# A change to a kernel

A Trainium2 kernel in raw Bass for eight cores. Each change is traced through the code before it is run; then its result is given, and at the end why.

## The inputs

The reference program's inputs, by name, type and shape, before any split over the cores:

~~~text
x: float32 [8, 256, 128]
ctx_1024: float32 [8, 512, 128]
mask_BxS2_bk1: bool [8, 512]
L0_xattn_Wq: float32 [128, 128]
L0_xattn_bq: float32 [128]
L0_xattn_Wk: float32 [128, 128]
L0_xattn_bk: float32 [128]
L0_xattn_Wv: float32 [128, 128]
L0_xattn_bv: float32 [128]
L0_xattn_Wo: float32 [128, 128]
L0_xattn_bo: float32 [128]
L0_xattn_w1: float32 [64, 3]
L0_xattn_b1: float32 [64]
L0_xattn_w2: float32 [64, 64]
L0_xattn_b2: float32 [64]
L0_xattn_w3: float32 [1, 64]
L0_xattn_b3: float32 [1]
L0_ffn_rms_w: float32 [128]
L0_ffn_gate_w: float32 [8, 128]
L0_ffn_W1: float32 [8, 128, 512]
L0_ffn_b1: float32 [8, 512]
L0_ffn_W2: float32 [8, 512, 128]
L0_ffn_b2: float32 [8, 128]
L1_xattn_Wq: float32 [128, 512]
L1_xattn_Wkv: float32 [128, 1024]
L1_xattn_Wo: float32 [512, 128]
L1_xattn_ln_x_g: float32 [128]
L1_xattn_ln_x_b: float32 [128]
L1_xattn_ln_l_g: float32 [128]
L1_xattn_ln_l_b: float32 [128]
L1_xattn_ln_o_g: float32 [128]
L1_xattn_ln_o_b: float32 [128]
L1_ffn_router_w: float32 [128, 8]
L1_ffn_expert_bias: float32 [8]
L1_ffn_w1: float32 [8, 128, 128]
L1_ffn_w2: float32 [8, 128, 128]
L1_ffn_w3: float32 [8, 128, 128]
L1_ffn_sw1: float32 [128, 128]
L1_ffn_sw2: float32 [128, 128]
L1_ffn_sw3: float32 [128, 128]
~~~

## The kernel

This version passes the check below. Parts that the changes do not touch are left out, as marked.

~~~python
from contextlib import ExitStack
import numpy as np
import concourse.bass as bass
from concourse import mybir
F32 = mybir.dt.float32
F32R = mybir.dt.float32r
BF16 = mybir.dt.bfloat16
U8 = mybir.dt.uint8
I32 = mybir.dt.int32
ACT = mybir.ActivationFunctionType
ALU = mybir.AluOpType
AX = mybir.AxisListType
CORES = 8
P = 128
SQ, SK, D = 256, 512, 128
QT, KT = SQ // P, SK // P
H0, DK = 16, 8
SIDE = 4
QUADS = H0 // SIDE
WIDE = P // SIDE
KLOW, QLOW = (0, 0, 1), (0, 1, 0)
ROWS = len(KLOW) * DK
GROUPS = 2
GH = H0 // GROUPS
GQ = GH // SIDE
NROW = SIDE * GQ * QT
LAG = GH + 3
ALONE = H0 - LAG - 1
NE1ST, NE2 = 3, 10
H1, DH = 8, 64
INNER = H1 * DH
IC = INNER // P
NK1 = SK + SQ
KJ = NK1 // P
HALFK = NK1 // 2
E0, F0 = 8, 512
FC = F0 // P
E1 = 8
NE1 = E1 + 1
TH = 64
JOINED = {
    "first": (("X", QT * D), ("ident", P)),
    "keys": (("ctxT", SK), ("wkT", QUADS * P), ("bk", QUADS), ("bklow", QUADS), ("klow", 1)),
    "queries": (("wqT", QUADS * P), ("bq", QUADS), ("bqlow", QUADS), ("qlow", 1)),
    "values": (("CN", KT * D), ("wvT", D), ("bv", 1), ("gx", 1), ("bx", 1)),
    "consts": (("boB", D), ("woT", D), ("sel", SIDE), ("w1c", 3 * TH), ("w2T", TH), ("w3c", P), ("b1c", 1), ("b2c", 1), ("b3c", 1)),
    "late": (("rmsw", 1), ("gwT", E0), ("rank", E0), ("b1t", E0 * FC), ("b2t", D), ("gl", D), ("bl", D), ("gout", D), ("bout", D), ("rw", E1), ("biasB", E1)),
}
LN_EPS, RMS_EPS = 1e-5, 1e-6
C0 = 1.0 / DK ** 0.5
K_STEP, Q_STEP = {1: 0, 2: 3, 3: 6}, {1: 1, 2: 4, 3: 7}
K_BANK, Q_BANK = (0, 4, 7, 6), (3, 5, 4, 7)
CT_STEP, V_STEP = 2, 5
K1_BANK = (0, 1, 4, 5)
LOG_T_MIN, LOG_T_MAX = -2.302585092994046, 2.302585092994046
MASKED = 1e30
WARM = (11, 4, 4, 2, 4, 2, 2, 11, 7, 6, 0, 5, 2, 2, 2, 4)
E = 2.718281828459045
PASSES = ((0, 0), (1, 0), (0, 1))
class Steps:
    def __init__(self, eng, sem):
        self.eng, self.sem, self.n = eng, sem, 0
    def mark(self, ins):
        self.n += 1
        ins.then_inc(self.sem, 1)
    def wait(self, later=0):
        self.eng.wait_ge(self.sem, self.n - later)
    def done(self, ins):
        self.mark(ins)
        self.wait()
def product(nc, out, lhsT, rhs, before_low=None):
    for n, (i, j) in enumerate(PASSES):
        if j and before_low:
            before_low()
        mm = nc.tensor.matmul(out, lhsT(i), rhs(j), start=(n == 0), stop=(n == len(PASSES) - 1))
    return mm
def keep_busy(nc, t, n, bank):
    for _ in range(n):
        nc.tensor.matmul(t["ps"][:, bank, :], t["zeros"][:, 0:P], t["zeros"][:, :], start=True, stop=True)
def column(h):
    return (h // GH) * GH + (h % SIDE) * GQ + (h % GH) // SIDE
def values0_bank(k):
    return 7 if k == QUADS - 1 else 6
def s2_banks(g):
    return (4, 5) if g < ALONE else ((2, 3), (0, 1), (4, 5))[(g - ALONE) % 3]
def build(nc, dram, out):
    es = ExitStack()
    with es:
        t = tensors(nc, es)
        s = semaphores(nc, es)
        t["ps"] = es.enter_context(nc.psum_tensor("ps", [P, 8, 512], F32))
        with nc.Block() as block:
            @block.sync
            def _(sp):
                load_first(sp, nc, t, s, dram)
                load_weights(sp, nc, t, s, dram)
                move_pairs(sp, t, s)
                store(sp, nc, t, s, out)
            @block.gpsimd
            def _(pool):
                gpsimd_program(pool, nc, t, s, dram)
            @block.tensor
            def _(pe):
                attention0_tensor(pe, nc, t, s)
                experts0_tensor(pe, nc, t, s)
                attention1_tensor(pe, nc, t, s)
                experts1_tensor(pe, nc, t, s)
            @block.scalar
            def _(act):
                attention0_scalar(act, nc, t, s, dram)
                experts0_scalar(act, nc, t, s)
                attention1_scalar(act, nc, t, s)
                experts1_scalar(act, nc, t, s)
            @block.vector
            def _(dve):
                st = Steps(dve, s["dve_steps"])
                attention0_vector(dve, st, nc, t, s)
                experts0_vector(dve, st, nc, t, s)
                attention1_vector(dve, st, nc, t, s)
                experts1_vector(dve, st, nc, t, s)
def tensors(nc, es):
    t = {}
    def sb(name, shape, dt=F32):
        a = es.enter_context(nc.sbuf_tensor(name, shape, dt))
        t[name] = a
    def two(name, shape, dt=F32, n=2):
        t[name] = [es.enter_context(nc.sbuf_tensor(f"{name}{i}", shape, dt)) for i in range(n)]
    for name, parts in JOINED.items():
        sb(name, [P, sum(n for _, n in parts)])
        at = 0
# ... lines 131 to 151 left out
    sb("eps", [P, 2])
    sb("zeros", [P, 512], BF16)
    sb("front", [P, NK1 + 2 * SQ])
    t["GT"] = t["front"][0:E0, NK1 + SQ:NK1 + 2 * SQ]
# ... lines 156 to 161 left out
    sb("K1", [P, QUADS, SK], F32R)
    sb("V0", [P, KT, H0, WIDE])
    sb("prodsel", [P, H0])
    sb("e1all", [P, 4 * QT * SK])
# ... lines 166 to 168 left out
    after = 2 * FC * SQ
# ... lines 170 to 174 left out
    t["wkvraw"], t["wqraw"] = t["e2all"][:, 0:2 * INNER], t["e2all"][:, 2 * INNER:3 * INNER]
    two("minv", [P, SIDE, GQ, QT], n=GROUPS)
    two("bst", [P, GH * QT, 6], n=GROUPS)
    two("maxT", [NROW, P], F32R, n=GROUPS)
# ... lines 179 to 203 left out
    two("gwp", [P, E0], F32R)
    for n in ("L", "ex", "base", "key", "k1", "k2", "G"):
        sb(n, [P, QT, E0])
    for n in ("mx", "den", "kmx"):
# ... lines 208 to 238 left out
    t["upp"] = [[w[:, i * NE1 * D:(i + 1) * NE1 * D] for w in up] for i in range(2)]
    return t
def semaphores(nc, es):
    names = """
# ... lines 243 to 246 left out
    c_stats c_scales cn_ready ct_mm ct_out lv_ready
    s1_mm s1_min e1_ready e1_used max_mm max_out max_rows0 max_rows1 f_ready features m1_mm g1 m2_mm g2 m3_mm
    logt_ready invt_ready t_ready s2_mm e2_ready pv_mm ot0_out ot0_mm on_ready on_mm on_out wo0_mm x1_ready
    v1_mm v1_out k1_mm k1_high k1_low masked_ready wqkv_split
    x1_stats x1_root x1_scale xn1_ready xt1_mm xt1_high xt1_low gw_split l0_mm shifted0 exps0 gates0 gt_mm gt_out bias_mm
# ... lines 252 to 258 left out
    return {n: es.enter_context(nc.semaphore(n)) for n in names}
def load_first(sp, nc, t, s, dram):
    sp.dma_start(t["first"][:, :], dram["first"]).then_inc(s["first_loaded"], 16)
    sp.dma_start(t["values"][:, :], dram["values"]).then_inc(s["values_loaded"], 16)
    sp.dma_start(t["consts"][:, :], dram["consts"]).then_inc(s["consts_loaded"], 16)
    sp.dma_start(t["wqkvraw"], dram["wqkv"]).then_inc(s["wqkv_loaded"], 16)
def load_weights(sp, nc, t, s, dram):
# ... lines 266 to 271 left out
    for i in range(GROUPS):
        sp.wait_ge(s["max_out"], i + 1)
        row = t["Q1"][ROWS:ROWS + 1, i * GQ:(i + 1) * GQ, :].bitcast(F32)
        rows = bass.AP(row.tensor, row.offset, [[WIDE * row.ap[0][0], SIDE], [1, GQ * SQ]])
        sp.dma_start(rows, t["maxT"][i][:, :].bitcast(F32)).then_inc((s["max_rows0"], s["max_rows1"])[i], 16)
    sp.wait_ge(s["w1_split"], E0)
# ... lines 278 to 282 left out
def move(sp, dst, src, done):
    sp.dma_start(dst.bitcast(F32), src.bitcast(F32)).then_inc(done, 16)
def move_keys(sp, t, pairs, keys, low, done):
    a, b = slice(0, DH), slice(DH, P)
    move(sp, t["Kc"][1][b, pairs, keys], t["Kc"][0][b, pairs, keys], done)
    move(sp, t["Kc"][1][a, pairs, keys], low[b, :, :], done)
def move_keys_back(sp, t, pairs, keys, low, done):
    move(sp, t["Kc"][0][DH:P, pairs, keys], low[0:DH, :, :], done)
def move_pairs(sp, t, s):
# ... lines 292 to 297 left out
    for pairs, jobs, done in ((slice(1, 2), 2, s["pair1_moved"]), (slice(2, IC), 4, s["pairs_moved"])):
        sp.wait_ge(s["job_dve"], jobs)
        other = slice(pairs.start - 1, pairs.stop - 1)
        move_keys(sp, t, pairs, keys, t["Klow"][:, other, :], done)
        for half in (slice(0, DH), slice(DH, P)):
            move(sp, t["QB"][half, other, :], t["Qc"][0][DH:P, pairs, :], done)
        sp.wait_ge(done, 4 * 16)
        move_keys_back(sp, t, pairs, keys, t["Klow"][:, other, :], done)
        sp.wait_ge(s["qlow_ready"], 1)
        move(sp, t["Qc"][0][DH:P, pairs, :], t["Qc"][0][0:DH, pairs, :], done)
def store(sp, nc, t, s, out):
    sp.wait_ge(s["z_added"], NE1)
    sp.dma_start(out.rearrange("(t p) d -> p t d", p=P), t["X"][:, :, :]).then_inc(s["stored"], 16)
    sp.wait_ge(s["stored"], 16)
def root_scale(pool, st, nc, t, var, r1, out, eps, done):
    st.done(nc.gpsimd.tensor_scalar(r1, var, eps, None, ALU.add))
    nc.gpsimd.tensor_tensor(out, r1, t["mhalf"][:, 0:r1.shape[1]], ALU.pow).then_inc(done, 1)
    pool.wait_ge(done, 1)
def router_exps(pool, nc, t, shifted, done):
    pool.wait_ge(shifted, 1)
    nc.gpsimd.tensor_tensor(t["ex"][:, :, :], t["base"][:, :, :], t["ex"][:, :, :], ALU.pow).then_inc(done, 1)
    pool.wait_ge(done, 1)
def split_weights(pool, st, nc, raw, high, low):
    st.done(nc.gpsimd.tensor_copy(high, raw))
    return nc.gpsimd.tensor_tensor(low, raw, high.bitcast(F32), ALU.subtract)
def gpsimd_program(pool, nc, t, s, dram):
    st = Steps(pool, s["pool_steps"])
# ... lines 325 to 327 left out
    pool.wait_ge(s["eps_set"], 1)
    st.done(nc.gpsimd.memset(t["base"][:, :, :], E))
    st.done(nc.gpsimd.memset(t["V0"][:, :, :, DK:WIDE], 0.0))
    nc.gpsimd.memset(t["V0"][:, :, :, DK:DK + 1], 1.0).then_inc(s["v0_set"], 1)
    pool.wait_ge(s["v0_set"], 1)
    pool.wait_ge(s["c_stats"], 1)
    root_scale(pool, st, nc, t, t["cmv"][:, :, 1], t["cr1"][:, :], t["crstd"][:, :], LN_EPS, s["c_scales"])
    def low_parts(k):
        pool.wait_ge(s["k_whole"], k)
        nc.gpsimd.tensor_tensor(t["K1"][:, k, :], t["Kf"], t["Kh"][:, k, :].bitcast(F32), ALU.subtract).then_inc(s["k_ready"], 1)
        pool.wait_ge(s["k_ready"], k + 1)
        pool.wait_ge(s["q_whole"], k)
        nc.gpsimd.tensor_tensor(t["Q1"][:, k, :], t["Qf"], t["Qh"][:, k, :].bitcast(F32), ALU.subtract).then_inc(s["q_ready"], 1)
        pool.wait_ge(s["q_ready"], k + 1)
# ... lines 342 to 374 left out
    pool.wait_ge(s["qlow_zeroed"], 2)
def token_stats(dve, st, nc, src, stats, mv, tiles, done, last_ready=None):
    for i in range(tiles):
        if last_ready and i == tiles - 1:
            dve.wait_ge(*last_ready)
        st.mark(nc.vector.bn_stats(stats[:, i, :], src[:, i, :]))
    for i in range(tiles):
        st.wait(later=tiles - 1 - i)
        ins = nc.vector.bn_aggr(mv[:, i, :], stats[:, i, :])
    ins.then_inc(done, 1)
def normed(dve, nc, t, out, src, mv, rstd, tiles, scales, done):
    dve.wait_ge(scales, 1)
    for i in range(tiles):
        ins = nc.vector.tensor_scalar(out[:, i, :], src[:, i, :], mv[:, i, 0:1], rstd[:, i:i + 1], ALU.subtract, ALU.mult)
    ins.then_inc(done, 1)
def attention0_tensor(pe, nc, t, s):
    ps = t["ps"]
    def keys(k):
        if k == 0:
            pe.wait_ge(s["keys_loaded"], 16)
        if k == 3:
            pe.wait_ge(s["ct_out"], 1)
        nc.tensor.matmul(ps[:, K_BANK[k], :], t["wkT"][:, k * P:(k + 1) * P], t["ctxT"], start=True, stop=True).then_inc(s["k_mm"], 1)
    def queries(k):
        if k == 0:
            pe.wait_ge(s["queries_loaded"], 16)
            pe.wait_ge(s["xt_ready"], 1)
        if k >= 2:
            pe.wait_ge(s["k_whole"], k - 1)
        nc.tensor.matmul(ps[:, Q_BANK[k], 0:SQ], t["wqT"][:, k * P:(k + 1) * P], t["XnT"][:, :], start=True, stop=True).then_inc(s["q_mm"], 1)
    def values0():
        pe.wait_ge(s["values_loaded"], 16)
        pe.wait_ge(s["q_whole"], 1)
        for j in range(KT):
            mm = nc.tensor.matmul(ps[:, 5, j * P:(j + 1) * P], t["ctxT"][:, j * P:(j + 1) * P], t["wvT"], start=True, stop=True)
        mm.then_inc(s["v_mm"], 1)
    def context_transpose():
        pe.wait_ge(s["cn_ready"], 1)
        for j in range(KT):
            mm = nc.tensor.transpose(ps[:, 6, j * P:(j + 1) * P], t["CN"][:, j, :], t["ident"])
        mm.then_inc(s["ct_mm"], 1)
    def score1(h):
        base, quad = WIDE * (h % SIDE), h // SIDE
        if h % SIDE == 0:
            pe.wait_ge(s["k_ready"], quad + 1)
            pe.wait_ge(s["q_ready"], quad + 1)
        if h >= 2:
            pe.wait_ge(s["e1_ready"], h - 1)
        for q in range(QT):
            mm = nc.tensor.matmul(ps[:, 2 * (h % 2) + q, :], t["Q1"][base:base + ROWS, quad, q * P:(q + 1) * P],
                                  t["K1"][base:base + ROWS, quad, :], start=True, stop=True)
        mm.then_inc(s["s1_mm"], 1)
    def maxima_transpose(i):
        pe.wait_ge(s["s1_min"], (i + 1) * GH)
        pe.wait_ge(s["q_whole"], QUADS - 1)
        nc.tensor.transpose(ps[0:NROW, 7, 0:P], t["minv"][i][:, :, :, :].rearrange("p a b c -> p (a b c)"),
                            t["ident"][:, :]).then_inc(s["max_mm"], 1)
    def temperature1(i):
        pe.wait_ge(s["features"], 1)
        pe.wait_ge(s["max_out"], i + 1)
        o = ps[0:TH, 7, P:P + GH]
        fmin = t["minv"][i][:, :, :, :].rearrange("p a b q -> p (a b) q")
        fvar = t["fvar"][i][:, :].rearrange("p (u q) -> p u q", q=QT)
        nc.tensor.matmul(o, t["w1c"][:, 0, :], t["prodsel"][:, i * GH:(i + 1) * GH], start=True, stop=False)
        for q in range(QT):
            nc.tensor.matmul(o, t["w1c"][:, 1, :], fmin[:, :, q], start=False, stop=False)
        pe.wait_ge(s["f_ready"], i + 1)
        for q in range(QT):
            mm = nc.tensor.matmul(o, t["w1c"][:, 2, :], fvar[:, :, q], start=False, stop=(q == QT - 1))
        mm.then_inc(s["m1_mm"], 1)
    def temperature2(i):
        pe.wait_ge(s["g1"], i + 1)
        nc.tensor.matmul(ps[0:TH, 7, P + 32:P + 32 + GH], t["w2T"][:, :], t["h1"][:, :], start=True, stop=True).then_inc(s["m2_mm"], 1)
    def temperature3(i):
        pe.wait_ge(s["g2"], i + 1)
        nc.tensor.matmul(ps[:, 7, P + 64:P + 64 + GH], t["w3c"][:, :], t["h2"][:, :], start=True, stop=True).then_inc(s["m3_mm"], 1)
    def score2_free(g):
        b = s2_banks(g)[0]
        if g % GH == 0:
            pe.wait_ge((s["max_rows0"], s["max_rows1"])[g // GH], 16)
        before = [x for x in range(g) if s2_banks(x)[0] == b]
        if before:
            pe.wait_ge(s["e2_ready"], before[-1] + 1)
        else:
            pe.wait_ge(s["e1_ready"], H0 if b < 4 else 1)
            pe.wait_ge(s["v_out"], 1)
    def score2_tile(g, j):
        base, quad, b = WIDE * (g % SIDE), g // SIDE, s2_banks(g)[0]
        return nc.tensor.matmul(ps[:, b + j // 2, (j % 2) * SQ:(j % 2 + 1) * SQ],
                                t["K1"][base:base + ROWS + 1, quad, j * P:(j + 1) * P],
                                t["Q1"][base:base + ROWS + 1, quad, :], start=True, stop=True)
    def score2(g):
        score2_free(g)
        for j in range(KT):
            mm = score2_tile(g, j)
        mm.then_inc(s["s2_mm"], 1)
    def score2_pair(g):
        score2_free(g)
        score2_free(g + 1)
        for j in range(KT):
            for x in (g, g + 1):
                mm = score2_tile(x, j)
                if j == KT - 1:
                    mm.then_inc(s["s2_mm"], 1)
    def values(k, tiles=range(KT)):
        if tiles[0] == 0:
            pe.wait_ge(s["e2_ready"], SIDE * (k + 1))
            if k == 0:
                pe.wait_ge(s["v_out"], 1)
                pe.wait_ge(s["k_whole"], QUADS - 1)
            elif k < QUADS - 1:
                pe.wait_ge(s["ot0_out"], k)
            else:
                pe.wait_ge(s["v1_out"], NV1)
        for j in tiles:
            for g in range(SIDE):
                h = SIDE * k + g
                mm = nc.tensor.matmul(ps[g * WIDE:(g + 1) * WIDE, values0_bank(k), 0:SQ], t["V0"][:, j, h, :], t["e2"][h % NE2][:, j, :],
                                      start=(j == 0), stop=(j == KT - 1))
        if tiles[-1] == KT - 1:
            mm.then_inc(s["pv_mm"], 1)
    def output_transposes(k):
        if k == 0:
            pe.wait_ge(s["e2_ready"], max(g for g in range(H0) if s2_banks(g)[0] == 2) + 1)
        pe.wait_ge(s["ot0_out"], k + 1)
        for q in range(QT):
            mm = nc.tensor.transpose(ps[:, 2 + q, k * P:(k + 1) * P], t["OT0"][:, k, q * P:(q + 1) * P], t["ident"][:, :])
        if k == QUADS - 1:
            mm.then_inc(s["ot0_mm"], 1)
    def values1(j):
        if j == 0:
            pe.wait_ge(s["logt_ready"], GROUPS)
        else:
            pe.wait_ge(s["v1_out"], j)
        context_values1(pe, nc, t, s, j)
    def keys1(m):
        pe.wait_ge(s["e2_ready"], H0)
        pe.wait_ge(s["wqkv_split"], 3)
        product(nc, ps[:, K1_BANK[m], :], lambda p: t["wkvp"][p][:, m * P:(m + 1) * P], lambda p: t["LTp"][p][:, 0:SK]).then_inc(s["k1_mm"], 1)
    def warm(h):
        if h == CT_STEP + 1:
            pe.wait_ge(s["ct_out"], 1)
        if h == V_STEP + 1:
            pe.wait_ge(s["v_out"], 1)
        if h == V_STEP + 3:
            pe.wait_ge(s["k_whole"], QUADS - 1)
        bank = 7 if h <= CT_STEP else 6 if h <= V_STEP or h > V_STEP + 2 else 5
        keep_busy(nc, t, WARM[h], bank)
    pe.wait_ge(s["zeros_set"], 1)
    keep_busy(nc, t, 16, 1)
    pe.wait_ge(s["first_loaded"], 16)
    keep_busy(nc, t, 6, 1)
    pe.wait_ge(s["xn_ready"], 1)
    for i in range(QT):
        mm = nc.tensor.transpose(ps[:, 2, i * P:(i + 1) * P], t["Xn"][:, i, :], t["ident"])
    mm.then_inc(s["xt_mm"], 1)
    keys(0)
    queries(0)
    keep_busy(nc, t, 4, 1)
    score1(0)
    score1(1)
    for h in range(H0):
        if 1 <= h and h + 1 < H0 and h != GH + 3:
            score1(h + 1)
        for k in range(1, QUADS):
            if h == K_STEP[k]:
                keys(k)
            if h == Q_STEP[k]:
                queries(k)
        if h == CT_STEP:
            context_transpose()
        if h == V_STEP:
            values0()
        if h == GH + 1:
            maxima_transpose(0)
        if h == GH + 2:
            temperature1(0)
            score1(h + 2)
            keep_busy(nc, t, 3, 6)
            temperature2(0)
            keep_busy(nc, t, 2, 6)
            temperature3(0)
        if LAG <= h < H0 - 1:
            if h > LAG:
                keep_busy(nc, t, 7 if h == LAG + 1 else 3, 6)
            score2(h - LAG)
        warm(h)
    g = ALONE
    maxima_transpose(1)
    values(0, range(1))
    temperature1(1)
    score2_pair(g)
    values(0, range(1, 2))
    temperature2(1)
    values(0, range(2, KT))
    temperature3(1)
    score2(g + 2)
    values1(0)
    score2(g + 3)
    pe.wait_ge(s["ot0_out"], 1)
    keep_busy(nc, t, 6, 6)
    for k in range(1, QUADS - 1):
        score2_pair(g + 4 * k)
        if k == 1:
            values1(1)
        else:
            pe.wait_ge(s["ot0_out"], k)
            keep_busy(nc, t, 3, 6)
        values(k, range(1))
        score2_pair(g + 4 * k + 2)
        values(k, range(1, KT))
    for k in range(QUADS - 1):
        output_transposes(k)
    values(QUADS - 1)
    keys1(0)
    output_transposes(QUADS - 1)
    keys1(1)
    pe.wait_ge(s["on_ready"], 1)
    for q in range(QT):
        mm = nc.tensor.transpose(ps[:, 7, q * P:(q + 1) * P], t["On"][:, q, :], t["ident"][:, :])
    mm.then_inc(s["on_mm"], 1)
    for q in range(QT):
        nc.tensor.matmul(ps[:, 2 + q, 0:P], t["bv"].to_broadcast([P, P]), t["woT"][:, :], start=True, stop=False)
    pe.wait_ge(s["on_out"], 1)
    for q in range(QT):
        mm = nc.tensor.matmul(ps[:, 2 + q, 0:P], t["OnT"][:, q * P:(q + 1) * P], t["woT"][:, :], start=False, stop=True)
    mm.then_inc(s["wo0_mm"], 1)
    keys1(2)
    keys1(3)
NV1 = 2
def context_values1(pe, nc, t, s, j):
    if j == 0:
        pe.wait_ge(s["lv_ready"], 1)
        pe.wait_ge(s["wqkv_split"], 1)
    product(nc, t["ps"][:, v1_bank(j), :], lambda p: t["LTp"][p][:, j * P:(j + 1) * P],
            lambda p: t["wkvp"][p][:, INNER:2 * INNER]).then_inc(s["v1_mm"], 1)
def v1_bank(j):
    return 7 if j < NV1 else j
def load_table(nc, t, function, n):
    nc.scalar.activation(t["unused"][:, n:n + 1], t["eps"][:, 0:1], function)
def root(act, nc, t, out, var, stats, done, scale=1.0, eps=0):
    act.wait_ge(stats, 1)
    nc.scalar.activation(out[:, :], var, ACT.Sqrt, scale=scale, bias=t["eps"][:, eps:eps + 1]).then_inc(done, 1)
def inverse_root(dve, nc, out, r, rooted, done):
    dve.wait_ge(rooted, 1)
    nc.vector.reciprocal(out[:, :], r[:, :]).then_inc(done, 1)
def attention0_scalar(act, nc, t, s, dram):
    ps = t["ps"]
    act.dma_start(t["keys"][:, :], dram["keys"]).then_inc(s["keys_loaded"], 16)
    act.dma_start(t["queries"][:, :], dram["queries"]).then_inc(s["queries_loaded"], 16)
    def high_keys(k):
        act.wait_ge(s["k_mm"], k + 1)
        nc.scalar.activation(t["Kh"][:, k, :], ps[:, K_BANK[k], :], ACT.Identity, scale=t["klow"],
                             bias=t["bklow"][:, k:k + 1]).then_inc(s["k_high"], 1)
        if k:
            if k > 1:
                act.wait_ge(s["k_ready"], k)
            nc.scalar.activation(t["Kf"], ps[:, K_BANK[k], :], ACT.Identity, bias=t["bk"][:, k:k + 1],
                                 accum_out=t["ksum"][:, k:k + 1]).then_inc(s["k_whole"], 1)
    def high_queries(k):
        act.wait_ge(s["q_mm"], k + 1)
        nc.scalar.activation(t["Qh"][:, k, :], ps[:, Q_BANK[k], 0:SQ], ACT.Identity, scale=t["qlow"],
                             bias=t["bqlow"][:, k:k + 1]).then_inc(s["q_high"], 1)
        if k:
            if k > 1:
                act.wait_ge(s["q_ready"], k)
            nc.scalar.activation(t["Qf"], ps[:, Q_BANK[k], 0:SQ], ACT.Identity, bias=t["bq"][:, k:k + 1],
                                 accum_out=t["qsum"][:, k:k + 1]).then_inc(s["q_whole"], 1)
# ... lines 643 to 652 left out
    def exps1(h):
        act.wait_ge(s["s1_min"], h + 1)
        if h >= NE1ST:
            act.wait_ge(s["e1_used"], h - NE1ST + 1)
        for q in range(QT):
            a = nc.scalar.activation(t["e1"][h % NE1ST][:, q, :], ps[:, 2 * (h % 2) + q, :], ACT.Exp, scale=-1.0,
                                     bias=t["minv"][h // GH][:, h % SIDE, h % GH // SIDE, q:q + 1])
        a.then_inc(s["e1_ready"], 1)
    def exps2(g):
        act.wait_ge(s["s2_mm"], g + 1)
        if g % GH == 0:
            act.wait_ge(s["t_ready"], g // GH + 1)
        if g == 0:
            act.wait_ge(s["wqkv_split"], 3)
        if g == H0 - LAG:
            act.wait_ge(s["e1_used"], H0)
        if g == NE2 - 1:
            act.wait_ge(s["w1_split"], E0)
        if g >= NE2:
            act.wait_ge(s["pv_mm"], (g - NE2) // SIDE + 1)
        b, c = s2_banks(g)[0], column(g)
        nc.scalar.activation(t["e2"][g % NE2][:, :, :].rearrange("p j q -> p (j q)"),
                             ps[:, b:b + 2, :].rearrange("p a b -> p (a b)"), ACT.Exp,
                             scale=t["tscale"][:, c:c + 1]).then_inc(s["e2_ready"], 1)
    def maxima_rows(i):
        act.wait_ge(s["max_mm"], i + 1)
        nc.scalar.copy(t["maxT"][i][:, :], ps[0:NROW, 7, 0:P]).then_inc(s["max_out"], 1)
    def temperature(i):
        act.wait_ge(s["m1_mm"], i + 1)
        nc.scalar.activation(t["h1"][:, :], ps[0:TH, 7, P:P + GH], ACT.Gelu, bias=t["b1c"][:, :]).then_inc(s["g1"], 1)
        act.wait_ge(s["m2_mm"], i + 1)
        nc.scalar.activation(t["h2"][:, :], ps[0:TH, 7, P + 32:P + 32 + GH], ACT.Gelu, bias=t["b2c"][:, :]).then_inc(s["g2"], 1)
    def inverse(i):
        act.wait_ge(s["logt_ready"], i + 1)
        nc.scalar.activation(t["invt"][:, :], t["logt"][:, :], ACT.Exp, scale=-1.0).then_inc(s["invt_ready"], 1)
    def high_keys1(m):
        act.wait_ge(s["k1_mm"], m + 1)
        nc.scalar.copy(t["Kc"][0][:, m, 0:SK], ps[:, K1_BANK[m], :]).then_inc(s["k1_high"], 1)
    for h in range(H0):
        exps1(h)
        for k in range(1, QUADS):
            if h == K_STEP[k]:
                high_keys(k)
            if h == Q_STEP[k]:
                high_queries(k)
        if h == V_STEP:
            act.wait_ge(s["v0_set"], 1)
            act.wait_ge(s["v_mm"], 1)
            nc.scalar.copy(t["V0"][:, :, :, 0:DK], ps[:, 5, :].rearrange("p (j h d) -> p j h d", j=KT, h=H0)).then_inc(s["v_out"], 1)
        if h == CT_STEP:
            act.wait_ge(s["values_loaded"], 16)
            act.wait_ge(s["ct_mm"], 1)
# ... lines 705 to 707 left out
        if h == GH + 2:
            temperature(0)
        if h == LAG:
            inverse(0)
        if h > LAG:
            exps2(h - LAG - 1)
        if h == H0 - 1:
            maxima_rows(1)
    load_table(nc, t, ACT.Gelu, 2)
    temperature(1)
    load_table(nc, t, ACT.Exp, 3)
    for g in range(H0 - LAG - 1, H0):
        exps2(g)
        if g == H0 - LAG:
            inverse(1)
    load_table(nc, t, ACT.Sqrt, 4)
# ... lines 724 to 731 left out
def attention0_vector(dve, st, nc, t, s):
    ps = t["ps"]
    def keys0():
        dve.wait_ge(s["k_high"], 1)
        nc.vector.scalar_tensor_tensor(t["K1"][:, 0, :], ps[:, K_BANK[0], :], t["bk"][:, 0:1], t["Kh"][:, 0, :].bitcast(F32),
                                       ALU.add, ALU.subtract, t["ksum"][:, 0:1]).then_inc(s["k_ready"], 1)
    def queries0():
        dve.wait_ge(s["q_high"], 1)
        nc.vector.scalar_tensor_tensor(t["Q1"][:, 0, :], ps[:, Q_BANK[0], 0:SQ], t["bq"][:, 0:1], t["Qh"][:, 0, :].bitcast(F32),
                                       ALU.add, ALU.subtract, t["qsum"][:, 0:1]).then_inc(s["q_ready"], 1)
    nc.vector.memset(t["zeros"][:, :], 0.0).then_inc(s["zeros_set"], 1)
    dve.wait_ge(s["first_loaded"], 16)
    token_stats(dve, st, nc, t["X"], t["stats"], t["mv"], QT, s["x_stats"])
# ... lines 745 to 747 left out
    dve.wait_ge(s["queries_loaded"], 16)
    nc.vector.tensor_scalar(t["bqs"], t["bqs"], -C0, None, ALU.mult).then_inc(s["bq_ready"], 1)
    dve.wait_ge(s["values_loaded"], 16)
    token_stats(dve, st, nc, t["CN"], t["cstats"], t["cmv"], KT, s["c_stats"])
# ... lines 752 to 756 left out
    def constants():
        dve.wait_ge(s["consts_loaded"], 16)
        dve.wait_ge(s["xn_ready"], 1)
        st.mark(nc.vector.tensor_tensor(t["X"][:, :, :], t["X"][:, :, :],
                                        t["boB"].rearrange("p (a d) -> p a d", a=1).to_broadcast([P, QT, D]), ALU.add))
        for f, c in enumerate((-1.0 / (SQ * SK), -1.0 / SQ, 1.0 / (SQ * (SK - 1.0) * (SK / 2) ** 2))):
            st.mark(nc.vector.tensor_scalar(t["w1c"][:, f, :], t["w1c"][:, f, :], c, None, ALU.mult))
    def features():
        dve.wait_ge(s["k_ready"], QUADS)
        dve.wait_ge(s["q_ready"], QUADS)
        st.done(nc.vector.tensor_tensor(t["ksum"][:, :], t["ksum"][:, :], t["qsum"][:, :], ALU.mult))
        for i in range(GROUPS):
            ins = nc.vector.tensor_tensor(
                t["prodsel"][:, i * GH:(i + 1) * GH].rearrange("p (g k) -> p g k", g=SIDE),
                t["sel"].rearrange("p (g a) -> p g a", a=1).to_broadcast([P, SIDE, GQ]),
                t["ksum"][:, i * GQ:(i + 1) * GQ].rearrange("p (a k) -> p a k", a=1).to_broadcast([P, SIDE, GQ]), ALU.mult)
        ins.then_inc(s["features"], 1)
    def row_min(h):
        dve.wait_ge(s["s1_mm"], h + 1)
        nc.vector.tensor_reduce(t["minv"][h // GH][:, h % SIDE, h % GH // SIDE, :], ps[:, 2 * (h % 2):2 * (h % 2) + QT, :], AX.X,
                                ALU.min).then_inc(s["s1_min"], 1)
# ... lines 778 to 792 left out
    def temperature_log(i):
        dve.wait_ge(s["m3_mm"], i + 1)
        st.done(nc.vector.tensor_scalar(t["logt"][:, :], ps[:, 7, P + 64:P + 64 + GH], t["b3c"][:, :], LOG_T_MIN, ALU.add, ALU.max))
        nc.vector.tensor_scalar(t["logt"][:, :], t["logt"][:, :], LOG_T_MAX, None, ALU.min).then_inc(s["logt_ready"], 1)
    def temperature_scale(i):
        dve.wait_ge(s["invt_ready"], i + 1)
        nc.vector.tensor_scalar(t["tscale"][:, i * GH:(i + 1) * GH], t["invt"][:, :], -0.5 / C0, None,
                                ALU.mult).then_inc(s["t_ready"], 1)
# ... lines 801 to 819 left out
    def output_copy(k):
        dve.wait_ge(s["pv_mm"], k + 1)
        nc.vector.tensor_copy(t["OT0"][:, k, :], ps[:, values0_bank(k), 0:SQ]).then_inc(s["ot0_out"], 1)
    def values1_out(j):
        dve.wait_ge(s["v1_mm"], j + 1)
        nc.vector.tensor_copy(t["V1"][:, j, :, :], ps[:, v1_bank(j), :].rearrange("p (h d) -> p h d", h=H1)).then_inc(s["v1_out"], 1)
# ... lines 826 to 843 left out
    ps = t["ps"]
# ... lines 845 to 847 left out
        mm = nc.tensor.transpose(ps[:, 7, i * P:(i + 1) * P], t["Xn"][:, i, :], t["ident"][:, :])
# ... lines 849 to 852 left out
    def low():
        pe.wait_ge(s["xt1_low"], 1)
    def up(e):
        pe.wait_ge(s["w1_split"], e + 1)
        if e >= 2:
            pe.wait_ge(s["h_out"], (e - 1) * FC)
        for f in range(FC):
            mm = product(nc, ps[:, 2 * (e % 2) + f // 2, (f % 2) * SQ:(f % 2 + 1) * SQ], lambda p: t["W1p"][p][:, e, f * P:(f + 1) * P],
                         lambda p: t["XnTp"][p][:, :], low if e == 0 and f == 0 else None)
            if f % 2:
                mm.then_inc(s["h_mm"], 1)
    def down(e):
        pe.wait_ge(s["down0a_loaded"] if e < E0 // 2 else s["down0b_loaded"], 16)
        pe.wait_ge(s["h_out"], (e + 1) * FC)
        if e == 0:
            pe.wait_ge(s["k1_low"], IC)
        if e >= 2:
            pe.wait_ge(s["y_added"], e - 1)
        for i in range(QT):
            for f in range(FC):
                mm = nc.tensor.matmul(ps[:, 4 + e % 2, i * P:(i + 1) * P], t["hT"][(e % 2) * FC + f][:, i * P:(i + 1) * P],
                                      t["W2"][:, e, f, :], start=(f == 0), stop=(f == FC - 1))
        mm.then_inc(s["y_mm"], 1)
# ... lines 876 to 878 left out
        mm = product(nc, ps[:, 6, i * E0:(i + 1) * E0], lambda p: t["XnTp"][p][:, i * P:(i + 1) * P], lambda p: t["gwp"][p][:, :])
# ... lines 880 to 895 left out
    ps = t["ps"]
# ... lines 897 to 909 left out
def over_experts(a):
    return a[:, :].rearrange("p (t a) -> p t a", a=1).to_broadcast([P, QT, E0])
def over_tiles(a):
    return a[:, :].rearrange("p (a e) -> p a e", a=1).to_broadcast([P, QT, E0])
def first_of_max(st, nc, t, dst, src):
    st.done(nc.vector.tensor_reduce(t["mx"][:, :], src[:, :, :], AX.X, ALU.max))
    st.done(nc.vector.tensor_tensor(t["key"][:, :, :], src[:, :, :], over_experts(t["mx"]), ALU.is_equal))
    st.done(nc.vector.tensor_tensor(t["key"][:, :, :], t["key"][:, :, :], over_tiles(t["rank"]), ALU.mult))
    st.done(nc.vector.tensor_reduce(t["kmx"][:, :], t["key"][:, :, :], AX.X, ALU.max))
    st.done(nc.vector.tensor_tensor(dst[:, :, :], t["key"][:, :, :], over_experts(t["kmx"]), ALU.is_equal))
def router_weights(dve, st, nc, w, wp, done):
    st.done(nc.vector.tensor_copy(wp[0][:, :], w[:, :]))
    nc.vector.tensor_tensor(wp[1][:, :], w[:, :], wp[0][:, :].bitcast(F32), ALU.subtract).then_inc(done, 1)
def experts0_vector(dve, st, nc, t, s):
    ps = t["ps"]
    dve.wait_ge(s["x1_ready"], 1)
    token_stats(dve, st, nc, t["X"], t["stats"], t["mv"], QT, s["x1_stats"])
    def low_keys1(m):
        dve.wait_ge(s["k1_high"], m + 1)
        low = t["Klowc"][:, m - 1, :] if m else t["Kc"][1][:, 0, 0:SK]
        nc.vector.tensor_tensor(low, ps[:, K1_BANK[m], :], t["Kc"][0][:, m, 0:SK].bitcast(F32), ALU.subtract).then_inc(s["k1_low"], 1)
# ... lines 931 to 974 left out
def own_half(r):
    return slice(r * DH, (r + 1) * DH)
def other_half(r):
    return own_half(1 - r)
JOBS = (("Q", 0, 4), ("K", 0, 1), ("Q", 2, 6), ("K", 2, 7), ("V", 0, 6))
EARLY = 3
VALUES_UNIT = 1
UNITS = H1 * QT
def values1_bank(c):
    return 0 if c == IC - 1 else 6
def project_bank(c):
    return 1 if c == IC - 1 else 6
def job_view(t, n):
    kind, m, bank = JOBS[n]
    src = t["ps"][:, bank, :].rearrange("p (c q) -> p c q", c=2)
    if kind == "Q":
        return (src, *(t["Qc"][p][:, m:m + 2, :] for p in range(2)))
    return (src, t["Kc"][0][:, m:m + 2, SK:NK1], t["Klow"][:, m - 1:m + 1, :] if m else None)
def attention1_tensor(pe, nc, t, s):
    ps = t["ps"]
# ... lines 995 to 1000 left out
        mm = nc.tensor.transpose(ps[:, 7, i * P:(i + 1) * P], t["Xn"][:, i, :], t["ident"][:, :])
# ... lines 1002 to 1005 left out
    def low():
        pe.wait_ge(s["lat_low"], 1)
    def job(n):
        kind, m, bank = JOBS[n]
        if kind == "V":
            pe.wait_ge(s["job_act"], n)
            pe.wait_ge(s["job_dve"], n)
        for a in range(2):
            half = ps[:, bank, a * SQ:(a + 1) * SQ]
            if kind == "Q":
                mm = product(nc, half, lambda p: t["wqp"][p][:, (m + a) * P:(m + a + 1) * P], lambda p: t["LTp"][p][:, SK:NK1],
                             low if n == 0 and a == 0 else None)
            elif kind == "K":
                mm = product(nc, half, lambda p: t["wkvp"][p][:, (m + a) * P:(m + a + 1) * P], lambda p: t["LTp"][p][:, SK:NK1])
            else:
                mm = product(nc, ps[:, bank + a, :], lambda p: t["LTp"][p][:, SK + a * P:SK + (a + 1) * P],
                             lambda p: t["wkvp"][p][:, INNER:2 * INNER])
        mm.then_inc(s["job_mm"], 1)
    def low_keys():
        pe.wait_ge(s["job_dve"], 2)
# ... lines 1026 to 1052 left out
    def transposes(u):
        pe.wait_ge(s["e_ready"], u + 1)
        if u:
            pe.wait_ge(s["et_dve"], u)
            pe.wait_ge(s["et_act"], u)
        else:
            pe.wait_ge(s["qlow_ready"], 1)
        for j in range(KJ):
            mm = nc.tensor.transpose(ps[:, 4 + j // 3, (j % 3) * P:(j % 3 + 1) * P], t["eA"][u % 2][:, j // 3, (j % 3) * P:(j % 3 + 1) * P],
                                     t["ident"][:, :])
            if j % 3 == 2:
                mm.then_inc(s["et_mm"], 1)
    def values(c, part):
        if part == 0:
            pe.wait_ge(s["et_dve"], 4 * (c + 1))
            pe.wait_ge(s["et_act"], 4 * (c + 1))
            if c == 0:
                pe.wait_ge(s["job_act"], len(JOBS))
                pe.wait_ge(s["job_dve"], len(JOBS))
            if c == IC - 1:
                pe.wait_ge(s["s_min"], UNITS)
            elif c:
                pe.wait_ge(s["y_added1"], c)
        n = KJ * 2 // 3
        for i in range(part * n, (part + 1) * n):
            j, r = i // 2, i % 2
            mm = nc.tensor.matmul(ps[r * DH:(r + 1) * DH, values1_bank(c), 0:SQ], t["V1"][:, j, 2 * c + r, :], t["eT"][c % 2][:, j, r, :],
                                  start=(j == 0), stop=(j == KJ - 1))
        if part == 2:
            mm.then_inc(s["pv1_mm"], 1)
    def project(c):
        if c == 0:
            pe.wait_ge(s["wod_loaded"], 16)
        pe.wait_ge(s["ot_out"], c + 1)
        for r in range(2):
            for q in range(QT):
                mm = nc.tensor.matmul(ps[:, project_bank(c) + r, (QT + q) * P:(QT + q + 1) * P], t["OT"][c % 2][r * DH:(r + 1) * DH, q * P:(q + 1) * P],
                                      t["wo"][r * DH:(r + 1) * DH, c, :], start=True, stop=True)
            mm.then_inc(s["wo1_mm"], 1)
    for n in range(EARLY):
# ... lines 1093 to 1096 left out
    for u in range(UNITS):
# ... lines 1098 to 1102 left out
        if u == VALUES_UNIT:
            job(EARLY + 1)
        if u >= 4 and u % 4 and u < UNITS - 1:
            values(u // 4 - 1, u % 4 - 1)
        if u >= 8 and u % 4 == 0:
            project(u // 4 - 2)
    project(IC - 2)
# ... lines 1110 to 1112 left out
def attention1_scalar(act, nc, t, s):
    ps = t["ps"]
# ... lines 1115 to 1123 left out
    def job(n):
        kind, m, bank = JOBS[n]
        act.wait_ge(s["job_mm"], n + 1)
        if kind == "V":
            ins = nc.scalar.copy(t["V1"][:, KT, :, :], ps[:, bank, :].rearrange("p (h d) -> p h d", h=H1))
        else:
            src, high, _ = job_view(t, n)
            ins = nc.scalar.activation(high, src, ACT.Copy, scale=-1.0 / DH if kind == "Q" else 1.0)
        ins.then_inc(s["job_act"], 1)
    def exps(u):
        act.wait_ge(s["s_min"], u + 1)
        e = t["eA"][u % 2]
        nc.scalar.activation(e, e, ACT.Exp, scale=-1.0, bias=t["mn"][:, u % 2:u % 2 + 1],
                             accum_out=t["den1"][:, u:u + 1]).then_inc(s["e_ready"], 1)
    def output_copy(c):
        act.wait_ge(s["pv1_mm"], c + 1)
        if c >= 2:
            act.wait_ge(s["wo1_mm"], 2 * (c - 1))
        nc.scalar.copy(t["OT"][c % 2], ps[:, values1_bank(c), 0:SQ]).then_inc(s["ot_out"], 1)
# ... lines 1143 to 1148 left out
    for u in range(UNITS):
        c, r, q = u // 4, u // QT % 2, u % QT
        if u >= 8 and u % 4 == 0:
            output_copy(c - 2)
        if u == UNITS - 1:
# ... lines 1154 to 1165 left out
def attention1_vector(dve, st, nc, t, s):
    ps = t["ps"]
# ... lines 1168 to 1180 left out
    def job(n):
        kind, m, bank = JOBS[n]
        if kind == "V":
            dve.wait_ge(s["job_mm"], n + 1)
            ins = nc.vector.tensor_copy(t["V1"][:, KT + 1, :, :], ps[:, bank + 1, :].rearrange("p (h d) -> p h d", h=H1))
        else:
            dve.wait_ge(s["job_act"], n + 1)
            src, high, low = job_view(t, n)
            if kind == "Q" and m == 0:
                ins = nc.vector.scalar_tensor_tensor(low[:, 0, :], src[:, 0, :], -1.0 / DH, high[:, 0, :].bitcast(F32), ALU.mult, ALU.subtract)
            elif kind == "Q":
                ins = low_queries(src, high, slice(0, 2), slice(m - 1, m + 1))
            elif m:
                ins = nc.vector.tensor_tensor(low, src, high.bitcast(F32), ALU.subtract)
            else:
                for c, low in ((0, t["Kc"][1][:, 0, SK:NK1]), (1, t["Klow"][:, 0, :])):
                    ins = nc.vector.tensor_tensor(low, src[:, c, :], high[:, c, :].bitcast(F32), ALU.subtract)
        ins.then_inc(s["job_dve"], 1)
    def low_queries(src, high, pairs, places):
        for r in range(2):
            half = own_half(r)
            ins = nc.vector.scalar_tensor_tensor(t["Qlow"][r][half, places, :], src[half, pairs, :], -1.0 / DH,
                                                 high[half, pairs, :].bitcast(F32), ALU.mult, ALU.subtract)
        return ins
    def second_pair():
        src, high, _ = job_view(t, 0)
        low_queries(src, high, slice(1, 2), slice(0, 1)).then_inc(s["qlow_ready"], 1)
    def row_min(u):
        dve.wait_ge(s["s_mm"], u + 1)
        if u >= 2:
            dve.wait_ge(s["et_mm"], 2 * (u - 1))
        nc.vector.tensor_tensor_reduce(t["eA"][u % 2], ps[:, 2 * (u % 2):2 * (u % 2) + 2, 0:HALFK], t["masked"], 1.0, 3e38, ALU.add,
                                       ALU.min, t["mn"][:, u % 2:u % 2 + 1]).then_inc(s["s_min"], 1)
    def inverse_sums(c):
        dve.wait_ge(s["e_ready"], 4 * (c + 1))
        st.done(nc.vector.reciprocal(t["rz1"][:, 4 * c:4 * c + 4], t["den1"][:, 4 * c:4 * c + 4]))
    def add_heads(c):
        for r in range(2):
            dve.wait_ge(s["wo1_mm"], 2 * c + r + 1)
            for q in range(QT):
                u = 4 * c + r * QT + q
                part, scale = ps[:, project_bank(c) + r, (QT + q) * P:(QT + q + 1) * P], t["rz1"][:, u:u + 1]
                if u < QT:
                    ins = nc.vector.tensor_scalar(t["y"][:, q, :], part, scale, None, ALU.mult)
                else:
                    if r == 0 and q:
                        dve.wait_ge(s["y_added1"], c)
                    else:
                        st.wait(later=r)
                    ins = nc.vector.scalar_tensor_tensor(t["y"][:, q, :], part, scale, t["y"][:, q, :], ALU.mult, ALU.add)
                if r and q:
                    ins.then_inc(s["y_added1"], 1)
                else:
                    st.mark(ins)
    dve.wait_ge(s["masked_ready"], 1)
    dve.wait_ge(s["kc_moved"], 3 * 16)
    for n in range(EARLY - 1):
        job(n)
    second_pair()
    row_min(0)
    job(EARLY - 1)
    row_min(1)
    job(EARLY)
    for u in range(UNITS):
        c, r, q = u // 4, u // QT % 2, u % QT
        dve.wait_ge(s["et_mm"], 2 * u + 1)
        if c >= 2:
            dve.wait_ge(s["pv1_mm"], c - 1)
        nc.vector.tensor_copy(t["eT"][c % 2][:, 0:3, r, q * P:(q + 1) * P], ps[:, 4, 0:3 * P].rearrange("p (j q) -> p j q", q=P)).then_inc(s["et_dve"], 1)
        if u + 2 < UNITS:
            row_min(u + 2)
        if u == VALUES_UNIT:
            job(EARLY + 1)
        if u >= 8 and u % 4 == 0:
            inverse_sums(c - 2)
            add_heads(c - 2)
        if u == UNITS - 2:
            st.done(nc.vector.tensor_tensor(t["X"][:, :, :], t["X"][:, :, :],
                                            t["bout"][:, :].rearrange("p (a d) -> p a d", a=1).to_broadcast([P, QT, D]), ALU.add))
            inverse_sums(IC - 2)
    inverse_sums(IC - 1)
    for c in range(IC - 2, IC):
        add_heads(c)
    st.wait()
    token_stats(dve, st, nc, t["y"], t["ystats"], t["ymv"], QT, s["y_stats"], last_ready=(s["y_added1"], IC))
    dve.wait_ge(s["y_stats"], 1)
# ... lines 1267 to 1276 left out
PLACE = [E1, *range(E1)]
NHID, NSILU = 4, 3
DOWN1_BANKS = (4, 5, 7, 6)
def down1_bank(e):
    return DOWN1_BANKS[e % len(DOWN1_BANKS)]
def up1(t, i, p, e):
    return t["upp"][i][p][:, PLACE[e] * D:(PLACE[e] + 1) * D]
def experts1_tensor(pe, nc, t, s):
    ps = t["ps"]
    keep_busy(nc, t, 26, 3)
    pe.wait_ge(s["xn3_ready"], 1)
    for i in range(QT):
        mm = nc.tensor.transpose(ps[:, 7, i * P:(i + 1) * P], t["Xn"][:, i, :], t["ident"][:, :])
    mm.then_inc(s["xt3_mm"], 1)
    keep_busy(nc, t, 3, 3)
    pe.wait_ge(s["up1_split"], 2)
    pe.wait_ge(s["wod_loaded"], 16)
    pe.wait_ge(s["rw_split"], 1)
    pe.wait_ge(s["xt3_high"], 1)
    def router():
        pe.wait_ge(s["xt3_low"], 1)
        for i in range(QT):
            mm = product(nc, ps[:, 6, i * E1:(i + 1) * E1], lambda p: t["XnTp"][p][:, i * P:(i + 1) * P], lambda p: t["rwp"][p][:, :])
        mm.then_inc(s["l1_mm"], 1)
    def up(e):
        if e >= NHID:
            pe.wait_ge(s["hid_ready"], e - NHID + 1)
        for i in range(2):
            mm = product(nc, ps[:, e % NHID, i * SQ:(i + 1) * SQ], lambda p: up1(t, i, p, e), lambda p: t["XnTp"][p][:, :],
                         before_low=router if e + i == 0 else None)
        mm.then_inc(s["u_mm"], 1)
    def down(e):
        pe.wait_ge(s["hid_ready"], e + 1)
        if e == DOWN1_BANKS.index(6):
            pe.wait_ge(s["shifted1"], 1)
        if e >= len(DOWN1_BANKS):
            pe.wait_ge(s["z_added"], e - len(DOWN1_BANKS) + 1)
        for i in range(QT):
            mm = nc.tensor.matmul(ps[:, down1_bank(e), i * P:(i + 1) * P], t["hid"][e % NHID][:, i * P:(i + 1) * P], t["wd"][:, PLACE[e], :],
                                  start=True, stop=True)
        mm.then_inc(s["z_mm"], 1)
    for e in range(NHID - 1):
# ... lines 1319 to 1324 left out
    ps = t["ps"]
# ... lines 1326 to 1337 left out
def experts1_vector(dve, st, nc, t, s):
    ps = t["ps"]
# ... lines 1340 to 1346 left out
    def hidden(e):
        dve.wait_ge(s["silu"], e + 1)
        if e >= NHID:
            dve.wait_ge(s["z_mm"], e - NHID + 1)
        nc.vector.tensor_tensor(t["hid"][e % NHID], t["hid"][NHID + e % NSILU], ps[:, e % NHID, SQ:2 * SQ], ALU.mult).then_inc(s["hid_ready"], 1)
    def add(e):
# ... lines 1353 to 1355 left out
        else:
            for i in range(QT):
                if e == 1 or i == QT - 1:
                    dve.wait_ge(s["z_added"], e)
                else:
# ... lines 1361 to 1386 left out
def kernel(**inputs):
# ... lines 1388 to 1390 left out
    w = lambda a: np.ascontiguousarray(a)
    def stacked(a, low=None):
        a = a.reshape(QUADS, SIDE, DK, -1)
        rooms = np.zeros((QUADS, SIDE, WIDE, a.shape[3]), np.float32)
        for part in range(len(KLOW)):
            if low is None or low[part]:
                rooms[:, :, part * DK:(part + 1) * DK] = a
        return rooms
    def stacked_weights(a):
        return stacked(a).reshape(QUADS * P, D).T
    def stacked_bias(a, low=None, last=0.0):
        rooms = stacked(a, low)
        rooms[:, :, ROWS] = last
        return rooms.reshape(QUADS, P).T
    def low_rows(low):
        rooms = np.zeros((SIDE, WIDE), np.float32)
        rooms[:, 0:ROWS] = np.repeat(low, DK)
        return rooms.reshape(P, 1)
    sel = np.zeros((SIDE, WIDE, SIDE), np.float32)
    for g in range(SIDE):
        sel[g, 0:DK, g] = 1
    col = lambda n: v[n].reshape(D, 1)
    rows = lambda a: np.broadcast_to(a.reshape(1, -1), (P, a.size))
    tiles = lambda a: a.reshape(-1, P, a.shape[1]).transpose(1, 0, 2).reshape(P, -1)
    by_row = lambda a: a.transpose(1, 0, 2).reshape(a.shape[1], -1)
    pieces = {
        "ident": np.eye(P, dtype=np.float32), "sel": sel.reshape(P, SIDE), "klow": low_rows(KLOW), "qlow": low_rows(QLOW),
        "wqT": stacked_weights(v["L0_xattn_Wq"]), "bq": stacked_bias(v["L0_xattn_bq"]), "bqlow": stacked_bias(v["L0_xattn_bq"], QLOW),
        "wkT": stacked_weights(v["L0_xattn_Wk"]), "bk": stacked_bias(v["L0_xattn_bk"], last=-1.0),
# ... lines 1420 to 1430 left out
    def join(name, more):
        parts = []
        for part, n in JOINED[name]:
            a = more[part] if part in more else pieces[part]
            whole = np.zeros((P, n), np.float32)
            whole[0:a.shape[0]] = a
            parts.append(whole)
        return np.concatenate(parts, axis=1)
# ... lines 1439 to 1454 left out
    dram = {n: nc.dram_tensor("in_" + n, a.shape, mybir.dt.from_np(a.dtype), kind="ExternalInput").ap()
            for n, a in cores[0].items()}
    out = nc.dram_tensor("out", [SQ, D], F32, kind="ExternalOutput").ap()
# ... lines 1458 to 1461 left out
~~~

## The check

Each version is built for the chip and then run in the instruction-level simulator with its race detector on. The run must end, and the outputs must be finite and agree with the reference within bounds. A version can fail by a data race, a semaphore race, a deadlock, NaN or inf, wrong values, a read of memory that it has not written, or a refusal by the build. The simulator fills memory that was never written with NaN and refuses most reads of bytes that still belong to an earlier tile.

## Change 1, to the kernel above

~~~diff
--- before.py
+++ after.py
@@ -54,7 +54,7 @@
 K1_BANK = (0, 1, 4, 5)
 LOG_T_MIN, LOG_T_MAX = -2.302585092994046, 2.302585092994046
 MASKED = 1e30
-WARM = (11, 4, 4, 2, 4, 2, 2, 11, 7, 6, 0, 5, 2, 2, 2, 4)
+WARM = (11, 5, 5, 3, 5, 3, 3, 11, 7, 8, 0, 5, 3, 3, 3, 4)
 E = 2.718281828459045
 PASSES = ((0, 0), (1, 0), (0, 1))
 class Steps:
@@ -549,14 +549,15 @@
             maxima_transpose(0)
         if h == GH + 2:
             temperature1(0)
+            keep_busy(nc, t, 2, 6)
             score1(h + 2)
             keep_busy(nc, t, 3, 6)
             temperature2(0)
-            keep_busy(nc, t, 2, 6)
+            keep_busy(nc, t, 3, 6)
             temperature3(0)
         if LAG <= h < H0 - 1:
             if h > LAG:
-                keep_busy(nc, t, 7 if h == LAG + 1 else 3, 6)
+                keep_busy(nc, t, 7 if h == LAG + 1 else 5, 6)
             score2(h - LAG)
         warm(h)
     g = ALONE
@@ -568,11 +569,15 @@
     temperature2(1)
     values(0, range(2, KT))
     temperature3(1)
+    score2_free(g + 2)
+    keep_busy(nc, t, 3, s2_banks(g + 2)[0])
     score2(g + 2)
     values1(0)
+    score2_free(g + 3)
+    keep_busy(nc, t, 4, s2_banks(g + 3)[0])
     score2(g + 3)
     pe.wait_ge(s["ot0_out"], 1)
-    keep_busy(nc, t, 6, 6)
+    keep_busy(nc, t, 3, 6)
     for k in range(1, QUADS - 1):
         score2_pair(g + 4 * k)
         if k == 1:
@@ -1238,8 +1243,8 @@
         job(n)
     second_pair()
     row_min(0)
+    row_min(1)
     job(EARLY - 1)
-    row_min(1)
     job(EARLY)
     for u in range(UNITS):
         c, r, q = u // 4, u // QT % 2, u % QT
~~~

### Trace

1. The hunks in order.
   - `WARM`: more filler at h = 1–6, 9 and 12–14. Banks 7, 6 and 5; still 16 entries.
   - Loop at h = GH + 2 = 10: two fillers in bank 6 before `score1(12)`, and three instead of two before `temperature3(0)`.
   - Loop at h = 13, 14: five fillers in bank 6 instead of three.
   - After the loop: `score2_free` plus fillers before `score2(g + 2)` and `score2(g + 3)`, in each pair's first bank; the bank-6 filler drops from 6 to 3.
   - attention1_vector: `row_min(1)` goes before `job(EARLY - 1)`. This touches banks 2, 3 and 6, `eA[1]`, `mn`, `s_min` and `job_dve`.

2. Warm fillers, bank by bank. For h = 0..2 the bank is 7. Its first real user is keys(2) at h = 3, so nothing is pending there. For h = 3..5 it is bank 6, after `pe.wait_ge(s["ct_out"], 1)` in `warm(3)`. For h = 6, 7 it is bank 5, after `v_out`. For h ≥ 8 it is bank 6 again. Could h = 9 overwrite keys(3), which sit in bank 6? `warm(8)` waits `k_whole` ≥ 3, and the last ACT read of that bank is the one incrementing to 3. Closed.

3. h = 10 and h = 12..14 fillers. Bank 6 is free from `warm(8)` until `values(0, range(1))`, which comes after the loop. `temperature1(0)` closes its accumulation in bank 7 with `stop`, and no filler enters bank 7 there, so a filler's `first_mm` cannot clear an open group. `score1(12)` keeps its wait `e1_ready` ≥ 11, and the fillers add no increment.

4. The post-loop fillers. LAG = 11, so ALONE = 16 − 11 − 1 = 4 = g. `s2_banks`: 0..3 give (4,5); 4 gives (2,3); 5 gives (0,1); 6 gives (4,5); 7 gives (2,3).
   - `score2_free(6)`: b = 4, before = [0,1,2,3], so it waits `e2_ready` ≥ 4. exps2(3), the last reader of bank 4, has finished. Three fillers write bank 4 only.
   - `score2_free(7)`: b = 2, before = [4], so it waits `e2_ready` ≥ 5. exps2(4) read banks 2 and 3 and has finished. Four fillers write bank 2 only.
   - The second call inside `score2` repeats the same wait with the same value, and neither 6 nor 7 is a multiple of GH, so no `max_rows` wait is involved.

5. Can a filler zero a result still wanted? In bank 4 the score tiles follow the fillers with `start=True` and overwrite both 256-column halves. Bank 2 is the same. exps2(6) waits `s2_mm` ≥ 7, incremented by the last tile, and the Trainium skill's TensorE page says matmuls complete in program order. Can a filler and a score collide as different row tiles? The PSUM page names different row tiles of one tiling mode; the filler contracts all 128 rows, so it also occupies the score's row group. It is no disjoint row tile running beside it.

6. Could the new waits deadlock? exps2(4) needs s2_mm ≥ 5, given by `score2_pair(4)` earlier on PE, and `t_ready` ≥ 1 only at g = 0. The same `e2_ready` ≥ 5 preceded score2(7) anyway. `values1(0)` stays before it. No new cycle.

7. Bank 6 around values(0). It accumulates in bank 6 from j = 0 to 3 while new fillers go to banks 4 and 2 only. The bank-6 fillers come after `pe.wait_ge(s["ot0_out"], 1)`, so the DVE copy is done. Lowering the count to 3 removes no wait.

8. Filler operands are `zeros`, BF16 [P, 512], set before `zeros_set`, with a [P, 512] fp32 output in one bank. Legal.

9. The row_min move. Job 2 is ("Q", 2, 6); row_min(1) waits `s_mm` ≥ 2 and reads banks 2 and 3 into `eA[1]`. Does score(1) need DVE's job 2? The printed `low_keys` waits `job_dve` ≥ 2, pair1's move waits 2, and the later pairs wait 4. Unit 1 uses pair 0, written by jobs 0 and 1. PE issues jobs 0 to 2 in `for n in range(EARLY)`, and its own `job` waits on `job_dve` only for kind V. The body of `score` and the lines around that loop are left out, so a hidden wait for 3 cannot be excluded.

10. Other effects of the move. ACT's job 2 waits only `job_mm` ≥ 3. Bank 6 is held for the V job by `job_dve` ≥ 4, still reached by `job(EARLY)` before the loop. `second_pair` still precedes, so `qlow_ready` is unchanged. `s_min` still rises 1 then 2 from DVE alone, and exps(1) still waits for 2. `eA[1]` and `mn` column 1 have no earlier reader in this phase. The memory under `eA` is left out; any alias used by job 2's matmuls is covered if those precede score(1) on PE.

11. Weighing. The riskiest new access is the filler into bank 2 before score2(7), closed by `pe.wait_ge(s["e2_ready"], before[-1] + 1)` with value 5. The residual risk is the left-out score code beside the moved row_min. No printed line yields a fault, so the forecast is that the version passes.

Verdict before the run: it passes the check (chance of passing: 90 in 100).

### Result

The version passed the check.

## Why change 1 passed

A near version failed with a data race:

~~~text
PsumBankConflict: PSUM bank conflict (core 0): PE WRITE(ps) and the earlier PE WRITE(ps) both use PSUM bank 7, partitions 0-31, and nothing orders them: the earlier instruction is PE instruction #59 and engine PE is only synchronized with PE instructions through #51. PSUM collision: two Tensor Engine matmuls from different row tiles (stationary operands at SBUF partitions 0 and 64, tiling mode 64x128) write the same PSUM bank quadrant (partitions 0-127 and 0-127) without ordering. The PE array runs different row tiles of one tiling mode concurrently; on trn2 this is NRT error 1004 (PSUM_COLLISION) at 4 or more fp32 columns per matmul and silently wrong sums at 1-2 columns.
[cut]
~~~

From that version to this one (the hunks that bear on the fault; 2 others are left out):

~~~diff
--- before.py
+++ after.py
@@ -78,7 +78,4 @@
     for _ in range(n):
         nc.tensor.matmul(t["ps"][:, bank, :], t["zeros"][:, 0:P], t["zeros"][:, :], start=True, stop=True)
-def beside(nc, t, base, bank):
-    half = P // 2 if base < P // 2 else 0
-    nc.tensor.matmul(t["ps"][:, bank, :], t["zeros"][half:half + P // 2, 0:P], t["zeros"][half:half + P // 2, :], start=True, stop=True)
 def column(h):
     return (h // GH) * GH + (h % SIDE) * GQ + (h % GH) // SIDE
@@ -417,5 +414,5 @@
             mm = nc.tensor.transpose(ps[:, 6, j * P:(j + 1) * P], t["CN"][:, j, :], t["ident"])
         mm.then_inc(s["ct_mm"], 1)
-    def score1(h, spare=None):
+    def score1(h):
         base, quad = WIDE * (h % SIDE), h // SIDE
         if h % SIDE == 0:
@@ -427,8 +424,5 @@
             mm = nc.tensor.matmul(ps[:, 2 * (h % 2) + q, :], t["Q1"][base:base + ROWS, quad, q * P:(q + 1) * P],
                                   t["K1"][base:base + ROWS, quad, :], start=True, stop=True)
-            if q == QT - 1:
-                mm.then_inc(s["s1_mm"], 1)
-            if spare is not None:
-                beside(nc, t, base, spare)
+        mm.then_inc(s["s1_mm"], 1)
     def maxima_transpose(i):
         pe.wait_ge(s["s1_min"], (i + 1) * GH)
@@ -470,12 +464,9 @@
                                 t["K1"][base:base + ROWS + 1, quad, j * P:(j + 1) * P],
                                 t["Q1"][base:base + ROWS + 1, quad, :], start=True, stop=True)
-    def score2(g, spare=None):
+    def score2(g):
         score2_free(g)
         for j in range(KT):
             mm = score2_tile(g, j)
-            if j == KT - 1:
-                mm.then_inc(s["s2_mm"], 1)
-            if spare is not None and j % 2:
-                beside(nc, t, WIDE * (g % SIDE), spare)
+        mm.then_inc(s["s2_mm"], 1)
     def score2_pair(g):
         score2_free(g)
@@ -521,6 +512,4 @@
         pe.wait_ge(s["wqkv_split"], 3)
         product(nc, ps[:, K1_BANK[m], :], lambda p: t["wkvp"][p][:, m * P:(m + 1) * P], lambda p: t["LTp"][p][:, 0:SK]).then_inc(s["k1_mm"], 1)
-    def spare_bank(h):
-        return 7 if h <= CT_STEP else 6 if h <= V_STEP or h > V_STEP + 2 else 5
     def warm(h):
         if h == CT_STEP + 1:
@@ -546,5 +536,5 @@
     for h in range(H0):
         if 1 <= h and h + 1 < H0 and h != GH + 3:
-            score1(h + 1, spare_bank(h - 1))
+            score1(h + 1)
         for k in range(1, QUADS):
             if h == K_STEP[k]:
@@ -560,13 +550,14 @@
         if h == GH + 2:
             temperature1(0)
-            score1(h + 2, 6)
+            keep_busy(nc, t, 2, 6)
+            score1(h + 2)
             keep_busy(nc, t, 3, 6)
             temperature2(0)
-            keep_busy(nc, t, 2, 6)
+            keep_busy(nc, t, 3, 6)
             temperature3(0)
         if LAG <= h < H0 - 1:
             if h > LAG:
-                keep_busy(nc, t, 7 if h == LAG + 1 else 3, 6)
-            score2(h - LAG, 6)
+                keep_busy(nc, t, 7 if h == LAG + 1 else 5, 6)
+            score2(h - LAG)
         warm(h)
     g = ALONE
@@ -579,8 +570,10 @@
     values(0, range(2, KT))
     temperature3(1)
-    keep_busy(nc, t, 3, 6)
+    score2_free(g + 2)
+    keep_busy(nc, t, 3, s2_banks(g + 2)[0])
     score2(g + 2)
     values1(0)
-    keep_busy(nc, t, 4, 6)
+    score2_free(g + 3)
+    keep_busy(nc, t, 4, s2_banks(g + 3)[0])
     score2(g + 3)
     pe.wait_ge(s["ot0_out"], 1)
~~~

The likeliest break is a filler on the TensorEngine writing a PSUM bank beside another access that nothing orders. The message's rule decides: matmuls from different row tiles of one tiling mode may not write one bank and quadrant unordered.

The near version's `beside` used 64-row operands. `score1(3, 7)` has base 96, so its fillers start at partition 0. `score1(4, 7)` has base 0, so they start at 64, in bank 7 too. Counting PE matmuls and transposes from 1, #51 is `queries(1)`, which `q_ready` ≥ 2 covers, if `WARM[0]` was 11 there. #59 is the last `beside` of `score1(3)` if `WARM[1]` was 4, as before the change; the near version's `WARM` is not printed. So the pair is likely #59 and a `beside` of `score1(4)`; the second id is not printed.

Here `beside` is gone. Each filler is `keep_busy`, with `t["zeros"][:, 0:P]` over all 128 rows, so no two fillers are different row tiles. The scores, which contract 24 or 25 rows in 32-row tiles, reuse their banks only after `e1_ready` or `e2_ready`.

The late fillers need a free bank. After `values(0, range(2, KT))` the near version wrote bank 6 before `pe.wait_ge(s["ot0_out"], 1)`, beside the copy in `output_copy(0)`: likely a second conflict, which the printed message does not report. Here `score2_free(g + 2)` waits `e2_ready` ≥ 4 before bank 4, and `score2_free(g + 3)` waits ≥ 5 before bank 2.

On a chip. No chip run of this version is shown, and a pass in the simulator leaves that open.

The trace in hindsight. Steps 4 and 5 decided it: banks 4 and 2 are released by `e2_ready` 4 and 5, and a filler spans all 128 rows. The near version confirms that row tiles were the risk. Step 7 is false in "It accumulates in bank 6 from j = 0 to 3 while new fillers go to banks 4 and 2 only": `values(0, range(2, KT))` ends that accumulation before those fillers. What remains in bank 6 is the read by `output_copy(0)`, which the same step closes with `ot0_out`. Steps 9 and 10 rested on the left-out body of `score` and memory of `eA`; the pass settles, for the simulator, that moving `row_min(1)` made no deadlock or race.

To carry over. When filler matmuls are added between row-tiled matmuls, check each filler's stationary start partition and row count against other unordered writes to its bank, and check that the bank's last reader on another engine has been waited for.
